# A change to a kernel

A Trainium2 kernel in raw Bass. Each change is traced through the code before it is run; then its result is given, and at the end why.

## The inputs

From the reference program:

~~~python
kernel_name = 'mk_decoder_preln_d1_seqx_r4_4040d3'
~~~

The reference program's inputs, by name, type and shape:

~~~text
x: float32 [16, 128, 256]
ctx_1024: float32 [16, 128, 256]
L0_attn_w_q: float32 [256, 256]
L0_attn_w_k: float32 [256, 256]
L0_attn_w_v: float32 [256, 256]
L0_xattn_Wq: float32 [8, 128, 256]
L0_xattn_bq: float32 [8, 128]
L0_xattn_Wk: float32 [8, 128, 256]
L0_xattn_bk: float32 [8, 128]
L0_xattn_Wv: float32 [8, 128, 256]
L0_xattn_bv: float32 [8, 128]
L0_xattn_Wc: float32 [256, 1024]
L0_xattn_bc: float32 [256]
L0_ffn_rw1: float32 [256, 256]
L0_ffn_rb1: float32 [256]
L0_ffn_rw2: float32 [256, 8]
L0_ffn_rb2: float32 [8]
L0_ffn_ew1: float32 [8, 256, 512]
L0_ffn_eb1: float32 [8, 512]
L0_ffn_ew2: float32 [8, 512, 256]
L0_ffn_eb2: float32 [8, 256]
~~~

## The kernel

This version passes the check below. Parts that the changes do not touch are left out, as marked.

~~~python
from contextlib import ExitStack
import numpy as np
import concourse.bass as bass
from concourse import mybir
F32 = mybir.dt.float32
F16 = mybir.dt.float16
BF16 = mybir.dt.bfloat16
U32 = mybir.dt.uint32
I32 = mybir.dt.int32
ALU = mybir.AluOpType
ACT = mybir.ActivationFunctionType
AX = mybir.AxisListType.X
P = 128
B, L, D = 16, 128, 256
GB = 4
G = B // GB
TOK = GB * L
KC = D // P
# ... lines 19 to 21 left out
E, HID = 8, 512
MC = HID // P
# ... lines 24 to 30 left out
ATTN_SCALE = DOWN * DOWN / float(D) ** 0.5
ROW = 2 * D + 2 * E
def bc(ap, shape):
    return ap.to_broadcast(shape)
class Room:
    def __init__(self, ap):
        self.ap, self.at = ap, 0
    def take(self, a, b):
        view = self.ap[:, self.at:self.at + a * b].rearrange("p (a b) -> p a b", a=a)
        self.at += a * b
        assert self.at <= self.ap.shape[1]
        return view
    def cells(self, n, dt=F32):
        words = -(-n * (2 if dt is F16 else 4) // 4)
        view = self.ap[:, self.at:self.at + words]
        self.at += words
        assert self.at <= self.ap.shape[1]
        return view if dt is F32 else view.bitcast(dt)
    def grid(self, a, b, dt=F32):
        return self.cells(a * b, dt).rearrange("p (a b) -> p a b", a=a)
SLOTS = 3
STEPS = 6
LAG = 3
TILES = (B * L * 2 + E * (P - 1)) // P
TRAIL = 2 * LAG + 2
GATES = 8
# ... lines 57 to 62 stand in the diff
REST = (B * L * 2 - FULL * P + E * (P - 1)) // P
assert FULL + REST == TILES
WORDS_FULL = -(-FULL // STEPS)
WORDS = WORDS_FULL - (-REST // STEPS)
JO, JN = 2 * OLD, 2 * GB
FAR = 16384
SKIP = 8192
RW = ROW // 2
CONSTS = (("before", P), ("iota_p", P), ("iota_t", TILES), ("steps", B), ("less", E * E), ("token", B), ("iota8", E),
          ("ident", P), ("octal", STEPS))
def column(t):
    return t if t < FULL else t - FULL + WORDS_FULL * STEPS
def decoder(nc, a, out):
# ... lines 76 to 80 left out
    picked = nc.dram_tensor("picked", [2 * B * L, D], F32, kind="Internal").ap()
    base = nc.dram_tensor("resid", [B * L, D], F32, kind="Internal").ap()
    split = nc.dram_tensor("split", [P, PARTS, MC, 2, D], F16, kind="Internal").ap()
    with ExitStack() as ctx:
        def sb(name, shape, dt=F32):
            return ctx.enter_context(nc.sbuf_tensor(name, shape, dt))
# ... lines 87 to 90 left out
        eidx, dc, identh = sb("eidx", [P, B, 2]), sb("dc", [P, sum(n for _, n in CONSTS)]), sb("identh", [P, P], F16)
        up_f, up, down = (sb("up_f", [P, E, KC * HID]), sb("up", [P, E, MC, 2, D], F16), sb("down", [P, E, MC, 2, D], F16))
        row = sb("row", [P, GB, ROW], F16)
        ge, gs, g1, g2 = (sb(n, [P, GB]) for n in ("ge", "gs", "g1", "g2"))
        m1, m2 = sb("m1", [P, GB, E]), sb("m2", [P, GB, E])
        room, cols = Room(dc), {}
        for name, n in CONSTS:
            cols[name] = room.cells(n)
        before, iota_p, iota_t, steps, less, token, iota8, ident, octal = (cols[k] for k, _ in CONSTS)
        room = Room(up_f[:].rearrange("p e n -> p (e n)").bitcast(F16))
        w2h, w2l = room.take(KC, 3072), room.take(KC, 3072)
        w1h, w1l = room.take(KC, 768), room.take(KC, 768)
        r1h, r1l = sb("r1h", [P, KC, D], F16), sb("r1l", [P, KC, D], F16)
        wch, wcl = sb("wch", [P, H, D], F16), sb("wcl", [P, H, D], F16)
        rw2s = sb("rw2s", [P, KC, E])
        rb1s, rb1half = sb("rb1s", [P, KC]), sb("rb1half", [P, KC])
        rb2s = sb("rb2s", [P, E])
        bias = sb("bias", [P, 3 * H])
        bcs = sb("bcs", [P, D])
        cst = sb("cst", [P, 2 * P + 5 * P])
        cosT = cst[:, 0:P]
        sinT = cst[:, P:2 * P]
        masks = sb("masks", [P, 5, P], BF16)
        identb = sb("identb", [P, P], BF16)
        still = sb("still", [P, TOK], F16)
        nhalf = sb("nhalf", [P, GB])
        room = Room(up[:, 0:E // 2].rearrange("p e m k d -> p (e m k d)").bitcast(F32))
        cg = room.take(KC, TOK)
        qr, kr, v1 = room.take(KC, TOK), room.take(KC, TOK), room.take(GB, D)
        xn = sb("xn", [P, GB, D])
        room = Room(up[:, E // 2:E].rearrange("p e m k d -> p (e m k d)"))
        xTh, xTl, cTh, cTl = (room.take(KC, TOK) for _ in range(4))
        nh, nl = (room.take(GB, D) for _ in range(2))
        stats, mv = sb("stats", [P, GB, 6]), sb("mv", [P, GB, 2])
        veps, rstd, rstd_up = sb("veps", [P, GB]), sb("rstd", [P, GB]), sb("rstd_up", [P, GB])
        rope = sb("rope", [P, 4, TOK])
        small = sb("small", [P, 2 * GB * P + GB * D])
        room = Room(small)
        p1, pT1, xg = room.take(GB, P), room.take(GB, P), room.take(GB, D)
        mx1, nm1, sum1, inv1 = (sb(n, [P, GB]) for n in ("mx1", "nm1", "sum1", "inv1"))
        room = Room(down[:].rearrange("p e m k d -> p (e m k d)").bitcast(F32))
        kT, qT = room.take(H, TOK), room.take(H, TOK)
        v2 = sb("v2", [P, GB, H * DH])
        p2, pn2, pT2 = (sb(n, [P, 2, 4, P]) for n in ("p2", "pn2", "pT2"))
        nm2, sum2, inv2 = (sb(n, [P, 2, 4]) for n in ("nm2", "sum2", "inv2"))
        outs = sb("outs", [P, B * D])
        room = Room(outs)
        oTh, oTl = (room.cells(2 * H * P, F16).rearrange("p (s h t) -> p s h t", s=2, h=H) for _ in range(2))
        x1, x2 = room.take(GB, D), room.take(GB, D)
        rTh, rTl = sb("rTh", [P, KC, TOK], F16), sb("rTl", [P, KC, TOK], F16)
        xb, th = rope[:, 0:2, :], rope[:, 2:4, :]
        lg, mx8 = sb("lg", [P, GB, E]), sb("mx8", [P, GB, E])
        ix8 = sb("ix8", [P, GB, E], U32)
        gd = sb("gd", [P, GB])
        ixf = sb("ixf", [P, GB, 2])
        raws, halved = sb("raws", [P, 2 * MC * D]), sb("halved", [P, 2 * MC * 2 * D], F16)
        raw = [raws[:, k * MC * D:(k + 1) * MC * D].rearrange("p (m d) -> p m d", m=MC) for k in range(2)]
        halves = [halved[:, k * MC * 2 * D:(k + 1) * MC * 2 * D].rearrange("p (m k d) -> p m k d", m=MC, k=2)
# ... lines 149 to 165 left out
        op_full, op_free = sem("op_full"), sem("op_free")
        TPA, TPB, PJ, SC, OV, OP = 7, 6, 18, (8, 6), 2, 6
# ... lines 168 to 196 left out
        row_out, base_out, up_hi, up_lo = (sem(n) for n in ("row_out", "base_out", "up_hi", "up_lo"))
        up_in, split_up_in, split_in = sem("up_in"), sem("split_up_in"), sem("split_in")
        spare_in, spare_hi, spare_lo = [sem(f"spare_in{q}") for q in range(3)], sem("spare_hi"), sem("spare_lo")
        room = Room(small)
        hot_old, hot_new = room.cells(2 * OLD * E), room.cells(2 * GB * E)
        both = room.grid(B, E, F16)
        over, mixed = room.grid(E, B), room.grid(E, E)
        place_old, place_new, rest = room.grid(OLD, E), room.grid(GB, E), room.grid(OLD, E)
        later = room.grid(OLD, E)
        slot, sloti, ti, ri = room.cells(JO + JN), room.cells(JO + JN, I32), room.cells(JO + JN, I32), room.cells(JO + JN, I32)
        tf, rf = room.cells(JO + JN, F16), room.cells(JO + JN)
        sign, signed = room.cells(B), room.cells(JO + JN)
        inv, mag, size, isneg, iszero, dsum = (room.cells(REST) for _ in range(6))
        texp, digits = room.cells(WORDS * STEPS), room.grid(WORDS, STEPS)
        packed = room.cells(WORDS)
        below = room.grid(REST, E)
# ... lines 213 to 219 stand in the diff
        b1, b2f, b2, b2l = room.cells(E * MC), room.cells(D), room.cells(D, F16), room.cells(D, F16)
        pick = room.cells(E * P, F16)
        hot_t = room.cells((JO + JN) * REST)
        placed = room.cells(2 * B * E)
        room = Room(cst)
        got = [room.cells(RW, U32) for _ in range(SLOTS)]
        room = Room(up_f[:, E // 2:E].rearrange("p e n -> p (e n)"))
        hT = [room.grid(MC, P) for _ in range(BANKS)]
        hTh = [room.grid(MC, P, F16) for _ in range(SLOTS)]
        hTl = [room.grid(MC, P, F16) for _ in range(SLOTS)]
        xt = [room.grid(4, P, F16) for _ in range(SLOTS)]
        room = Room(wch[:].rearrange("p h d -> p (h d)").bitcast(F32))
        ys = [room.cells(D) for _ in range(SLOTS)]
        resid = v2[:].rearrange("p b n -> p (b n)").rearrange("p (b d) -> p b d", b=B)
        z0 = up_f[:, 0:E // 2].rearrange("p e n -> p (e n)").rearrange("p (b d) -> p b d", b=B)
# ... lines 235 to 244 stand in the diff
        RANK_NEW, TABLE_NEW = USE + 8, USE + 9
        small_in, b2_hi, b2_lo, b2_lo_in = (sem(n) for n in ("small_in", "b2_hi", "b2_lo", "b2_lo_in"))
        chain, counted, hot_t_done, pay_done, lanes_done = (
            sem(n) for n in ("chain", "counted", "hot_t_done", "pay_done", "lanes_done"))
        idx_done, dst_done, texp_done, packed_done = (sem(n) for n in ("idx_done", "dst_done", "texp_done", "packed_done"))
        gathered = [sem(f"gathered{s}") for s in range(SLOTS)]
        scattered = [sem(f"scattered{s}") for s in range(SLOTS)]
        tp_full, tp_free, gated = sem("tp_full"), sem("tp_free"), sem("gated")
        h_full, h_kept, ht_full, silu_done, h_hi, h_lo = (
            sem(n) for n in ("h_full", "h_kept", "ht_full", "silu_done", "h_hi", "h_lo"))
        y_full, y_free, y_part = sem("y_full"), sem("y_free"), sem("y_part")
        z0_in, z1_in = ([sem(f"z{k}_in{g}") for g in range(G)] for k in range(2))
        early_done, out_done = sem("early_done"), sem("out_done")
        summed, fin_done, resid_in = sem("summed"), sem("fin_done"), sem("resid_in")
        picked_t = picked.rearrange("(k g p b) d -> k g p b d", k=2, b=GB, g=G)
# ... lines 260 to 262 left out
        def _(sp):
# ... lines 264 to 281 left out
            sp.sem_inc(base_out, 16)
# ... lines 283 to 295 left out
            def tokens(g):
                sp.wait_ge(ov_free, OV * (g - 1) + 2)
                sp.wait_ge(op_free, OP * (g - 1) + 2)
# ... lines 299 to 303 left out
            for r in range(G - 1):
# ... lines 305 to 310 left out
                sp.dma_start(base_t[r], x2[:]).then_inc(base_out, 16)
# ... lines 312 to 327 left out
            sp.dma_start(up[:, 0:E // 2], split[:, E:PARTS]).then_inc(split_up_in, 16)
# ... lines 329 to 336 left out
            sp.dma_start(b2[E:2 * E, :], b2l[0:E, :]).then_inc(b2_lo_in, 16)
            sp.wait_ge(wrow2, G)
            sp.dma_start(rows_t[G - 1], row[:].bitcast(U32)).then_inc(row_out, 16)
            sp.wait_ge(base_done, G + 1)
            sp.dma_start(base_t[G - 1], x2[:]).then_inc(base_out, 16)
            sp.wait_ge(base_out, 16 * G + 16)
# ... lines 343 to 361 stand in the diff
            sp.wait_ge(out_done, 16 * G)
            for s in range(SLOTS):
                sp.wait_ge(scattered[s], 16 * (TILES // SLOTS))
        @block.gpsimd
        def _(pool):
            pool.memset(still[:], 0.0).then_inc(still_set, 1)
            pool.memset(nhalf[:], -0.5).then_inc(nhalf_set, 1)
            pool.memset(euler[:], 2.718281828459045).then_inc(nhalf_set, 1)
# ... lines 370 to 373 left out
            def front(g, r=None):
                for i, dst in enumerate((qr, kr)):
# ... lines 376 to 388 left out
                pool.tensor_tensor(x1[:], x1[:], bcs[:].unsqueeze(1).to_broadcast([P, GB, D]), ALU.add)\
                    .then_inc(x1_bias, 1)
            def back(g, more):
                for n in range(8):
# ... lines 393 to 398 left out
                    for k in (slice(0, 2), slice(2, 4)):
                        pool.tensor_tensor(pn2[:, n % 2, k], p2[:, n % 2, k],
                                           inv2[:, n % 2, k].unsqueeze(2).to_broadcast([P, 2, P]), ALU.mult)\
# ... lines 402 to 409 left out
            def gather(t):
                s = t % SLOTS
                if t >= SLOTS:
                    pool.wait_ge(tp_free, t - SLOTS + 1)
                    pool.wait_ge(gated, t - SLOTS + 1)
                known = B if t >= FULL else OLD
                pool.indirect_dma_start(got[s], None, rows[0:known * L],
                                        bass.IndirectOffsetOnAxis(src_row[:, t:t + 1], 0),
                                        bounds_check=known * L - 1, oob_is_err=False).then_inc(gathered[s], 16)
            def scatter(t):
                s = t % SLOTS
# ... lines 421 to 425 left out
                pool.indirect_dma_start(picked, bass.IndirectOffsetOnAxis(dst_row[:, t:t + 1], 0), ys[s], None,
                                        bounds_check=2 * B * L - 1, oob_is_err=False).then_inc(scattered[s], 16)
# ... lines 428 to 434 left out
            for t in range(SLOTS, TILES):
# ... lines 436 to 439 left out
                if t >= TRAIL:
                    scatter(t - TRAIL)
                if t == CHOOSE + 5:
                    pool.wait_ge(gdiff, G)
                    pool.tensor_tensor(ge[:], euler[:], gd[:], ALU.pow).then_inc(gexp, 1)
                if t == NEW_LANES + 5:
                    pool.wait_ge(hot_t_done, 1)
                    pool.tensor_tensor(pay.rearrange("p (j t) -> p j t", j=JO + JN),
                                       hot_t.rearrange("p (j t) -> p j t", j=JO + JN),
                                       signed.unsqueeze(2).to_broadcast([P, JO + JN, REST]), ALU.mult).then_inc(pay_done, 1)
            def hidden_low(t):
                if t == BODY:
                    pool.wait_ge(h_lo, BODY)
# ... lines 453 to 461 stand in the diff
            def high(k, n, dst, bs=slice(0, GB)):
                act.wait_ge(ln[k]["xn"], n + 1)
                copy(dst, xn[:, bs]).then_inc(ln[k]["hi"], 1)
            def early(g, part):
                if part == 0:
                    act.wait_ge(cg_in, 16 * (g + 1))
                    copy(cTh[:], cg[:], UP).then_inc(c_hi, 1)
# ... lines 469 to 471 left out
            def turned(g):
                act.wait_ge(tpA_full, TPA * g + 1)
                copy(xTh[:], tpA[:].bitcast(F16)).then_inc(tpA_free, 1)
            def project(g, kind, js):
                for j in js:
# ... lines 477 to 480 left out
                    if kind == 1:
                        h0 = 512 * (j % 2)
                        copy(v2[:, j // 2, h0:h0 + 512], pj[s][:], DOWN).then_inc(pj_free[s], 1)
# ... lines 484 to 498 left out
            def part_high(r, k):
# ... lines 500 to 502 left out
                copy(halves[c][:, :, 0, :], raw[c][:], UP).then_inc(part_hi, 1)
            def weights_high(i, q, src):
                act.wait_ge(q, 16)
                copy(w2h[:, :, 1024 * i:1024 * i + 1024], src, UP).then_inc(w2_hi, 1)
            def front(g, r=None, final=False):
                if r is not None:
                    part_high(r, 1)
                for i, (bank_, full, free, use) in enumerate(((ov, ov_full, ov_free, OV * g), (op, op_full, op_free, OP * g))):
                    act.wait_ge(full, use + 1)
                    copy(v1[:, 2 * i:2 * i + 2, :], bank_[:], DOWN).then_inc(free, 1)
# ... lines 513 to 528 left out
                copy(pT1[:], tpA[:]).then_inc(tpA_free, 1)
                if r is not None:
                    act.wait_ge(sc_full[0], SC[0] * r + 7)
                    copy(rTh[:], sc0[:].bitcast(F16)).then_inc(sc_free[0], 1)
# ... lines 533 to 542 left out
                else:
                    act.wait_ge(r_in, 64)
                    copy(r1h[:], r1f, UP).then_inc(r1_hi, 1)
                    copy(rb1half[:], rb1s[:], 0.5).then_inc(r1_hi, 1)
# ... lines 547 to 550 left out
                copy(xTh[:], tpA[:].bitcast(F16)).then_inc(tpA_free, 1)
                if final:
                    spare_high(1)
                if r is None:
                    act.wait_ge(wc_in, 16)
                    copy(wch[:], wcf, UP).then_inc(wc_hi, 1)
# ... lines 557 to 559 left out
            def up_high():
                act.wait_ge(up_in, 16)
                copy(up[:, E // 2, :, 0, :], up_f[:, 0, :].rearrange("p (m d) -> p m d", m=MC), UP).then_inc(up_hi, 1)
            def spare_high(q):
# ... lines 564 to 568 left out
                copy(up[:, SPARE[q], :, 0, :], spare[q].rearrange("p (m d) -> p m d", m=MC), UP).then_inc(spare_hi, 1)
            def back(g, more):
# ... lines 571 to 574 left out
                for n in range(8 + 4):
                    if n >= 4:
                        m = n - 4
                        hh = 4 * (m % 2)
                        if m >= 4:
                            act.wait_ge(op_full, OP * g + 2 + m // 2 - 1)
                        act.wait_ge(pj_full[m % 2], PJ * g + PROJ + m // 2 + 1)
                        copy(oTh[:, (m // 2) % 2, hh:hh + 4, :].rearrange("p a b -> p (a b)"), pj[m % 2][:], MID)\
# ... lines 583 to 592 left out
                    if not more and n == 10:
                        act.wait_ge(small_in, 48)
                        copy(b2, b2f, UP).then_inc(b2_hi, 1)
# ... lines 596 to 601 left out
                    for i in range(4):
                        last = act.activation(p2[:, s, i, :], sc[s][:, i * P:(i + 1) * P], ACT.Exp,
# ... lines 604 to 609 left out
            copy(w1h, w1f, UP).then_inc(w1_hi, 1)
            high(1, 0, nh[:])
            act.wait_ge(cg_in, 16)
            copy(cTh[:], cg[:], UP).then_inc(c_hi, 1)
# ... lines 614 to 625 left out
            def last_turned(h):
                act.wait_ge(tpA_full, TPA * G + h + 1)
                t = slice(h * 2 * P, (h + 1) * 2 * P)
                copy(rTh[:, :, t], tpA[:].bitcast(F16).rearrange("p (c t) -> p c t", c=KC)[:, :, t]).then_inc(tpA_free, 1)
            def last_hidden(h):
                act.wait_ge(ov_full, HIDDEN[h] + KC - 1)
                for m in range(KC):
                    t = slice(h * 2 * P, (h + 1) * 2 * P)
                    act.activation(th[:, m, t], ov[:, m * 2 * P:(m + 1) * 2 * P], ACT.Tanh, bias=rb1half[:, m:m + 1],
# ... lines 635 to 641 stand in the diff
                    act.wait_ge(h_lo, t - BANKS + 1)
                if t in (0, FULL):
                    act.wait_ge(texp_done, (0, FULL).index(t) + 1)
                e = act.value_load(texp_i[0:1, bass.ds(column(t), 1)], min_val=0, max_val=E - 1)
                act.wait_ge(ht_full, t + 1)
                for m in range(MC):
                    last = act.activation(hT[k][:, m, :], ht[k][:, m * P:(m + 1) * P], ACT.Silu,
                                          bias=b1[:, bass.ds(e * MC + m, 1)], scale=DOWN)
                last.then_inc(silu_done, 1)
                n = t + 1 + max(t - BODY, 0)
                act.wait_ge(silu_done, n)
                if t >= SLOTS:
                    act.wait_ge(y_full, t - SLOTS + 1)
                if t < BODY:
                    act.activation(hTh[t % SLOTS][:], hT[k][:], ACT.Copy, scale=MID).then_inc(h_hi, 1)
                else:
                    copy(hT[k][:], hT[k][:], MID).then_inc(silu_done, 1)
                    act.wait_ge(silu_done, n + 1)
                    copy(hTh[t % SLOTS][:], hT[k][:]).then_inc(h_hi, 1)
            act.wait_ge(row_out, 16 * (G - 1) + 16)
            last_high(0)
            take(0)
            take(1)
            last_turned(0)
            def keep_hidden(t):
# ... lines 667 to 673 stand in the diff
                    act.wait_ge(y_free, BODY + 1)
                act.wait_ge(scattered[t % SLOTS], 16 * (t // SLOTS))
                act.wait_ge(y_full, t + 1)
                copy(ys[t % SLOTS], yb[t % BANKS][:, 0:D], gate[t % GATES][:]).then_inc(y_free, 1)
            for t in range(TILES + LAG + 1):
                if t - LAG - 1 >= BODY:
                    weigh_out(t - LAG - 1)
                if BODY <= t < TILES:
                    keep_hidden(t)
                if 0 < t <= TILES:
# ... lines 684 to 686 left out
                if t + 2 < TILES:
# ... lines 688 to 695 left out
        def _(dve):
# ... lines 697 to 734 left out
            def turned(g):
                dve.wait_ge(tpB_full, TPB * g + 1)
                dve.tensor_copy(xTl[:], tpB[:].bitcast(F16)).then_inc(tpB_free, 1)
# ... lines 738 to 746 left out
            def weights_low():
                dve.wait_ge(up_hi, 1)
                dve.scalar_tensor_tensor(out=up[:, E // 2, :, 1, :], in0=up_f[:, 0, :].rearrange("p (m d) -> p m d", m=MC),
                                         scalar=UP, in1=up[:, E // 2, :, 0, :], op0=ALU.mult,
                                         op1=ALU.subtract).then_inc(up_lo, 1)
            def spare_low(q):
                dve.wait_ge(spare_hi, q + 1)
                dve.scalar_tensor_tensor(out=up[:, SPARE[q], :, 1, :], in0=spare[q].rearrange("p (m d) -> p m d", m=MC),
                                         scalar=UP, in1=up[:, SPARE[q], :, 0, :], op0=ALU.mult,
# ... lines 756 to 764 left out
            def last_turned(h):
                dve.wait_ge(tpB_full, TPB * G + h + 1)
                t = slice(h * 2 * P, (h + 1) * 2 * P)
                dve.tensor_copy(rTl[:, :, t], tpB[:].bitcast(F16).rearrange("p (c t) -> p c t", c=KC)[:, :, t])\
# ... lines 769 to 784 left out
            def router_turned(r, u1):
                dve.wait_ge(sc_full[1], u1 + 1)
                dve.tensor_copy(rTl[:], sc1[:].bitcast(F16)).then_inc(sc_free[1], 1)
# ... lines 788 to 795 left out
            def choose(r, bank_, full, free, use):
                dve.wait_ge(full, use + 1)
                dve.scalar_tensor_tensor(out=lg[:], in0=bank_[:, 0:GB * E].rearrange("p (b e) -> p b e", b=GB),
                                         scalar=0.5, in1=rb2s[:].unsqueeze(1).to_broadcast([P, GB, E]),
# ... lines 800 to 811 left out
                iob = iota8.unsqueeze(1).to_broadcast([P, GB, E])
# ... lines 813 to 815 left out
                dve.tensor_copy(eidx[:, bass.ds(r * GB, GB), :], ixf[:]).then_inc(kept, 1)
                dve.tensor_tensor(m1[:], iob, ixf[:, :, 0:1].to_broadcast([P, GB, E]), ALU.is_equal)
                dve.tensor_tensor(m2[:], iob, ixf[:, :, 1:2].to_broadcast([P, GB, E]), ALU.is_equal).then_inc(hot, 1)
# ... lines 819 to 833 left out
            def front(g, r=None, final=False):
# ... lines 835 to 859 left out
                dve.tensor_reduce(mx1[:], sc0[:].rearrange("p (b t) -> p b t", b=GB), AX, ALU.max).then_inc(max1, 1)
# ... lines 861 to 882 left out
                dve.wait_ge(op_free, OP * g + 2)
# ... lines 884 to 893 left out
                dve.tensor_copy(xTl[:], tpB[:].bitcast(F16)).then_inc(tpB_free, 1)
# ... lines 895 to 908 left out
            def done(ins):
                step[0] += 1
                ins.then_inc(chain, 1)
            def settled():
                dve.wait_ge(chain, step[0])
# ... lines 914 to 931 left out
            def prefix(dst, src):
                done(dve.tensor_tensor(mixed, over_experts(src, E), less.rearrange("p (a b) -> p a b", a=E), ALU.mult))
                settled()
                done(dve.tensor_reduce(dst, mixed, AX, ALU.add))
            def slots_of(hot_k, place, first_j, n):
                at = 2 * E * (first_j // 2)
                flat = placed[:, at:at + 2 * n * E]
                done(dve.tensor_tensor(flat.rearrange("p (k c) -> p k c", k=2), hot_k.rearrange("p (k c) -> p k c", k=2),
                                       place.rearrange("p b e -> p (b e)").unsqueeze(1).to_broadcast([P, 2, n * E]), ALU.mult))
                settled()
                done(dve.tensor_reduce(slot[:, first_j:first_j + 2 * n], flat.rearrange("p (j e) -> p j e", e=E), AX, ALU.add))
            def tile_experts(first, tiles, count_, at):
                done(dve.tensor_tensor(last_t, first, tiles, ALU.add))
                settled()
                done(dve.tensor_tensor(below[:, 0:count_, :], over_experts(last_t, count_),
                                       iota_t[:, 0:count_].unsqueeze(2).to_broadcast([P, count_, E]), ALU.is_le))
                settled()
                done(dve.tensor_reduce(texp[:, at:at + count_], below[:, 0:count_, :], AX, ALU.add))
                settled()
                done(dve.tensor_scalar(texp[:, at:at + count_], texp[:, at:at + count_], float(E - 1), None, ALU.min))
            def pack(w0, w1):
# ... lines 953 to 955 left out
                done(dve.tensor_tensor(digits[:, w0:w1, :], texp[:, c].rearrange("p (i s) -> p i s", s=STEPS),
                                       octal.unsqueeze(1).to_broadcast([P, w1 - w0, STEPS]), ALU.mult))
                settled()
                done(dve.tensor_reduce(packed[:, w0:w1], digits[:, w0:w1, :], AX, ALU.add))
                settled()
                dve.tensor_copy(packed_i[:, w0:w1], packed[:, w0:w1]).then_inc(packed_done, 1)
            def lane_rows(j0, j1):
                dve.tensor_tensor(hot_r[:, j0:j1, :], iotah[:].unsqueeze(1).to_broadcast([P, j1 - j0, P]),
                                  rf[:, j0:j1].unsqueeze(2).to_broadcast([P, j1 - j0, P]), ALU.is_equal).then_inc(lanes_done, 1)
# ... lines 965 to 969 left out
            def old_counts():
# ... lines 971 to 973 left out
                done(dve.scalar_tensor_tensor(out=over[:, :, 0:OLD], in0=count.unsqueeze(2).to_broadcast([P, E, OLD]),
                                              scalar=-float(P - 1), in1=steps[:, 0:OLD].unsqueeze(1).to_broadcast([P, E, OLD]),
                                              op0=ALU.add, op1=ALU.is_gt))
                settled()
                done(dve.tensor_reduce(full_n, over[:, :, 0:OLD], AX, ALU.add))
            def old_tiles():
# ... lines 980 to 982 left out
                done(dve.tensor_scalar(quota, full_first, -1.0, float(FULL), ALU.mult, ALU.add))
                settled()
                done(dve.scalar_tensor_tensor(out=used, in0=quota, scalar=0.0, in1=full_n, op0=ALU.max, op1=ALU.min))
                dve.tensor_scalar(first_s, full_first, float(P), None, ALU.mult)
                settled()
                done(dve.tensor_scalar(used_s, used, float(P), None, ALU.mult))
            def old_places():
# ... lines 990 to 992 left out
                dve.tensor_tensor(ends_old[:, 1:G - 1], ranks[:, GB:OLD:GB, E - 1],
                                  used_s[:, E - 1:E].to_broadcast([P, G - 2]), ALU.max)
# ... lines 995 to 997 left out
                dve.scalar_tensor_tensor(out=rest, in0=later, scalar=-float(FAR), in1=ranks, op0=ALU.mult, op1=ALU.add)\
                    .then_inc(ov_free, 1)
                done(dve.scalar_tensor_tensor(out=place_old, in0=later, scalar=float(FAR), in1=place_old, op0=ALU.mult,
# ... lines 1001 to 1006 left out
                dve.tensor_scalar(rest_n, count, -float(FAR), None, ALU.add)
                done(dve.tensor_scalar(off_o, used_s, -1.0, float(FULL * P + FAR), ALU.mult, ALU.add))
            def old_lanes():
# ... lines 1010 to 1020 left out
                done(dve.tensor_tensor(hot_v, iotah[:, 0:FULL].unsqueeze(1).to_broadcast([P, JO, FULL]),
                                       tf[:, c].unsqueeze(2).to_broadcast([P, JO, FULL]), ALU.is_equal))
                settled()
                dve.tensor_tensor(pay[:, 0:JO * FULL].rearrange("p (j t) -> p j t", j=JO), hot_v,
                                  signed[:, c].unsqueeze(2).to_broadcast([P, JO, FULL]), ALU.mult).then_inc(pay_done, 1)
            def sources(use, n, at):
# ... lines 1027 to 1032 left out
                dve.tensor_scalar(src_row[:, at:at + n], mag[:, 0:n], -1.0, 0.0, ALU.add, ALU.max).then_inc(idx_done, 1)
            def targets(n, at):
                dve.tensor_scalar(size[:, 0:n], mag[:, 0:n], -1.0, None, ALU.add)
                dve.tensor_scalar(isneg[:, 0:n], inv[:, 0:n], 0.0, float(B * L), ALU.is_lt, ALU.mult)
                done(dve.tensor_scalar(iszero[:, 0:n], inv[:, 0:n], 0.0, float(SKIP), ALU.is_equal, ALU.mult))
# ... lines 1038 to 1040 left out
                dve.tensor_tensor(dst_row[:, at:at + n], dsum[:, 0:n], iszero[:, 0:n], ALU.add).then_inc(dst_done, 1)
            def new_counts():
# ... lines 1043 to 1045 left out
                done(dve.tensor_tensor(over, left.unsqueeze(2).to_broadcast([P, E, B]),
                                       steps.unsqueeze(1).to_broadcast([P, E, B]), ALU.is_gt))
                settled()
                done(dve.tensor_reduce(left_n, over, AX, ALU.add))
            def new_tiles():
# ... lines 1051 to 1053 left out
                done(dve.scalar_tensor_tensor(out=shift_o, in0=rest_first, scalar=float(P), in1=off_o, op0=ALU.mult, op1=ALU.add))
# ... lines 1055 to 1065 left out
            def new_lanes():
# ... lines 1067 to 1075 left out
                settled()
                dve.tensor_tensor(hot_t.rearrange("p (j t) -> p j t", t=REST),
                                  iotah[:, FULL:TILES].unsqueeze(1).to_broadcast([P, JO + JN, REST]),
                                  tf.unsqueeze(2).to_broadcast([P, JO + JN, REST]), ALU.is_equal).then_inc(hot_t_done, 1)
            def counts_of_ends():
                dve.tensor_copy(ends[:, G - 1:G], place_new[:, 0, E - 1:E])
# ... lines 1082 to 1095 stand in the diff
                dve.scalar_tensor_tensor(out=hTl[s][:], in0=hT[t % BANKS][:], scalar=MID, in1=hTh[s][:], op0=ALU.mult,
# ... lines 1097 to 1103 stand in the diff
                    dve.wait_ge(texp_done, (0, FULL).index(t) + 1)
                e = dve.value_load(texp_i[0:1, bass.ds(column(t), 1)], min_val=0, max_val=E - 1)
                dve.wait_ge(gathered[s], 16 * (t // SLOTS + 1))
                if t >= GATES:
                    dve.wait_ge(y_free, t - GATES + 2)
                dve.tensor_scalar(gate[t % GATES][:], got[s].bitcast(F32)[:, bass.ds(e + D, 1)], MID_DOWN, None,
                                  ALU.mult).then_inc(gated, 1)
            def weigh_out(t):
                s = t % SLOTS
                if t >= SLOTS:
                    dve.wait_ge(scattered[s], 16 * (t // SLOTS))
                dve.wait_ge(y_full, t + 1)
                g, y = gate[t % GATES], yb[t % BANKS]
# ... lines 1117 to 1120 left out
            def back(g, more):
# ... lines 1122 to 1148 left out
                def residual(b, src):
                    if b == 0:
                        dve.wait_ge(x1_bias, g + 1)
                        dve.wait_ge(base_out, 16 * g + 16)
                    dve.wait_ge(op_full, OP * g + 2 + b + 1)
                    dve.scalar_tensor_tensor(out=x2[:, b, :], in0=src[:, 0:D], scalar=MID_DOWN, in1=x1[:, b, :],
                                             op0=ALU.mult, op1=ALU.add).then_inc(op_free, 1)
                for n in range(8 + 5 if more else 8):
# ... lines 1157 to 1160 left out
                    if n < 8:
                        s = n % 2
                        dve.wait_ge(sc_full[s], (SC[0] * g + 1, SC[1] * g)[s] + n // 2 + 1)
                        dve.tensor_reduce(nm2[:, s, :], sc[s][:].rearrange("p (b t) -> p b t", b=4), AX, ALU.max,
# ... lines 1165 to 1200 left out
                if not more:
# ... lines 1202 to 1211 left out
                    dve.wait_ge(op_free, OP * g + 2 + 2)
# ... lines 1213 to 1223 left out
                dve.wait_ge(op_free, OP * (g + 1))
# ... lines 1225 to 1227 left out
            dve.tensor_copy(identh[:], ident).then_inc(ready, 1)
# ... lines 1229 to 1300 left out
            for g in range(G):
                b = slice(g * GB, (g + 1) * GB)
                dve.wait_ge(summed, g + 1)
                dve.wait_ge(z1_in[g], 16)
                dve.tensor_tensor(z0[:, b], z0[:, b], z1[:, b], ALU.add).then_inc(fin_done, 1)
        @block.tensor
        def _(pe):
            def transposes(bankA, bankB, hi, lo, fullA, fullB, lows, n):
                for dst, src, full in ((bankA, hi, fullA), (bankB, lo, fullB)):
# ... lines 1310 to 1312 left out
                    for c in range(KC):
                        for b in range(GB):
                            last = pe.transpose(view[:, c * TOK + b * P:c * TOK + (b + 1) * P],
                                                src(b, c), identh[:])
                    last.then_inc(full, 1)
            def three(out, whi, wlo, xhi, xlo):
                terms = [(c, w, v) for c in range(KC) for w, v in ((whi, xhi), (whi, xlo), (wlo, xhi))]
                for i, (c, w, v) in enumerate(terms):
# ... lines 1321 to 1368 left out
            def front(g, r=None):
# ... lines 1370 to 1376 left out
                first = ((ov, ov_full, ov_free, OV * g), (op, op_full, op_free, OP * g))
                for i, (bank_, full, free, use) in enumerate(first):
# ... lines 1379 to 1396 left out
                pe.matmul(sc0[:], identb[:], masks[:, 0:1, :].to_broadcast([P, 4, P]), start=True, stop=True,
# ... lines 1398 to 1409 left out
                for b in range(GB):
                    last = pe.transpose(tpA[:, b * P:(b + 1) * P], p1[:, b, :], ident)
# ... lines 1412 to 1417 left out
                for i, (bank_, full, free, use) in enumerate(first):
# ... lines 1419 to 1426 left out
                if r is None:
                    pe.wait_ge(wc_in, 16)
                    for h in range(H):
                        last = pe.matmul(sc1[:, 0:D], bias[:, 2 * H + h:2 * H + h + 1].to_broadcast([P, P]), wcf[:, h, :],
# ... lines 1431 to 1438 left out
            def ranks(bs, use_counted, free):
# ... lines 1440 to 1444 left out
                for b in range(n_all):
                    n = n_all - b
                    ins = pe.matmul(ov[:, (b + 1) * E:(n_all + 1) * E].rearrange("p (n e) -> p n e", n=n), onesh[:],
                                    both[:, bs.start + b:bs.start + b + 1, :].to_broadcast([P, n, E]), start=False, stop=True,
                                    skip_group_check=True)
                ins.then_inc(ov_full, 1)
            def table(entries, tiles, paid, lanes, free):
# ... lines 1452 to 1454 left out
                for j in range(entries):
                    ins = pe.matmul(ov[:, 0:tiles], hot_r[:, j, :], pay[:, j * tiles:(j + 1) * tiles],
                                    start=(j == 0), stop=(j == entries - 1))
                ins.then_inc(ov_full, 1)
            def turn(t):
# ... lines 1460 to 1469 stand in the diff
                pe.wait_ge(tpB_free, TPB * g + 2)
                project(g, 2, range(5))
                def turn_quad(m):
                    dst, full, free, use = ((tpA, tpA_full, tpA_free, TPA * g + 3),
                                            (tpB, tpB_full, tpB_free, TPB * g + 2))[m % 2]
                    pe.wait_ge(free, use + m // 2)
                    for i in range(4):
                        if i % 2 == 0:
                            pe.wait_ge(norm2, 16 * g + 2 * m + i // 2 + 1)
                        last = pe.transpose(dst[:, i * P:(i + 1) * P], pn2[:, m % 2, i, :], ident)
                    last.then_inc(full, 1)
                def scores(n):
# ... lines 1482 to 1487 left out
                    pe.matmul(sc[s][:], identb[:],
                              masks[:, 1 + 2 * (n % 2):3 + 2 * (n % 2), :].unsqueeze(2).to_broadcast([P, 2, 2, P]),
# ... lines 1490 to 1498 left out
                for n in range(8 + 4):
# ... lines 1500 to 1524 left out
                    if n in (6, 8, 10, 11):
# ... lines 1526 to 1534 left out
                        else:
                            pe.wait_ge(op_free, OP * g + 2 + b)
                        for h in range(H):
                            for k, (o, w) in enumerate(((oTh, wch), (oTl, wch), (oTh, wcl))):
# ... lines 1539 to 1560 left out
            def last_rows(h):
# ... lines 1562 to 1564 left out
                for dst, at, full in ((tpA, 0, tpA_full), (tpB, D, tpB_full)):
                    if at == D:
                        pe.wait_ge(ln[3]["lo"], G + h)
                    view = dst[:].bitcast(F16)
                    for c in range(KC):
                        for b in range(HALVES[h].start, HALVES[h].stop):
                            last = pe.transpose(view[:, c * TOK + b * P:c * TOK + (b + 1) * P],
                                                row[:, b, at + c * P:at + (c + 1) * P], identh[:])
# ... lines 1573 to 1589 left out
                last.then_inc(ov_full, 1)
            LOAD_AT = 4
            down_rows = down[:].rearrange("p e m k d -> p (e m k d)")
            next_turn = ctx.enter_context(pe.register("next_turn"))
            def load(i):
                pe.reg_load(next_turn, packed_i[0:1, i:i + 1])
# ... lines 1596 to 1615 stand in the diff
                q, y = t % SLOTS, yb[t % BANKS]
                pe.wait_ge(h_lo, t + 1)
                if t >= BODY:
                    pe.wait_ge(y_free, t)
                for m in range(MC) if t >= BODY else ():
                    at = e * (2 * MC * D) + m * 2 * D
                    for h, w in ((hTh, 0), (hTh, D), (hTl, 0)):
                        pe.matmul(y[:, 0:D], h[q][:, m, :], down_rows[:, bass.ds(at + w, D)],
                                  start=(m == 0 and h is hTh and w == 0), stop=False, skip_group_check=True)
                for m in range(MC) if t < BODY else ():
                    at = e * (2 * MC * D) + m * 2 * D
                    pe.matmul(y[:], hTh[q][:, m, :], down_rows[:, bass.ds(at, 2 * D)],
                              start=(m == 0), stop=False, skip_group_check=True)
                    pe.matmul(y[:, 0:D], hTl[q][:, m, :], down_rows[:, bass.ds(at, D)],
                              start=False, stop=False, skip_group_check=True)
                pe.matmul(y[:, 0:D], pick[:, bass.ds(e * P, P)], b2, start=False, stop=True,
# ... lines 1632 to 1637 left out
            before, own = None, experts()
            last_rows(0)
            pe.wait_ge(up_lo, 1)
            pe.wait_ge(spare_lo, 3)
            pe.wait_ge(split_up_in, 16)
            for t in range(TILES + LAG):
# ... lines 1644 to 1654 stand in the diff
                    pe.wait_ge(split_in, 64)
                    pe.wait_ge(b2_lo_in, 16)
                if t >= LAG:
                    old = column(t - LAG) % STEPS
                    same = t >= TILES or column(t) // STEPS == column(t - LAG) // STEPS
                    second_layer(t - LAG, (own if same else before)[old])
                if k == LOAD_AT and column(t) // STEPS + 1 < WORDS and t < TILES:
# ... lines 1662 to 1664 left out
                if t + 2 < TILES:
# ... lines 1666 to 1673 left out
                    last_logits()
                if t == NEW_COUNTS:
                    ranks(slice(OLD, B), 2, LOGITS)
                if t == NEW_LANES + 3:
                    table(JO + JN, REST, 2, JO // 8 + 1, RANK_NEW)
def extra_data(np, n, data):
# ... lines 1680 to 1686 stand in the diff
    data["eb1"] = n["L0_ffn_eb1"].reshape(E, MC, P).transpose(2, 0, 1).reshape(P, E * MC)
    data["pick_expert"] = np.repeat(np.tile(16.0 * np.eye(E), (2, 1)), P, axis=1).astype(np.float16)
    data["pick_expert"] = np.concatenate([data["pick_expert"], np.zeros((P - 2 * E, E * P), np.float16)])
    data["eb2"] = np.concatenate([n["L0_ffn_eb2"], np.zeros((P - E, D), n["L0_ffn_eb2"].dtype)])
    data["disp"] = np.concatenate([
        (p[:, None] < p[None, :]).astype(f), row(p), row(np.arange(TILES)), row(P * np.arange(B)),
        row((np.arange(E)[None, :] < np.arange(E)[:, None]).reshape(-1)),
        (P * np.arange(B)[None, :] + p[:, None] + 1).astype(f), row(np.arange(E)), np.eye(P, dtype=f),
        row(float(E) ** np.arange(STEPS))], axis=1)
# ... lines 1696 to 1710 left out
def kernel(**inputs):
# ... lines 1712 to 1714 left out
    def chunks(a):
        return a.reshape(KC, P, -1).transpose(1, 0, 2)
    n = {k: np.asarray(v) for k, v in inputs.items()}
    wq, wk, wv = n["L0_attn_w_q"], n["L0_attn_w_k"], n["L0_attn_w_v"]
    data = {
        "x": n["x"],
        "ctx": n["ctx_1024"].reshape(G, TOK, KC, P).transpose(0, 3, 2, 1),
        "w1": chunks(np.concatenate([wq[0::2], wq[1::2], wk[0::2], wk[1::2], wv], axis=0).T),
        "w2": chunks(np.concatenate([n["L0_xattn_" + w].reshape(H * DH, D) for w in ("Wk", "Wv", "Wq")], axis=0).T),
        "wc": n["L0_xattn_Wc"].T.reshape(H, DH, D).transpose(1, 0, 2),
# ... lines 1725 to 1727 left out
        "rb1": n["L0_ffn_rb1"].reshape(KC, P).T,
# ... lines 1729 to 1742 left out
~~~

## The check

Each version is built for the chip and then run in the instruction-level simulator with its race detector on. The run must end, and the outputs must be finite and agree with the reference within bounds. A version can fail by a data race, a semaphore race, a deadlock, NaN or inf, wrong values, a read of memory that it has not written, or a refusal by the build. The simulator fills memory that was never written with NaN and refuses most reads of bytes that still belong to an earlier tile.

## Change 1, to the kernel above

~~~diff
--- before.py
+++ after.py
@@ -57,6 +57,7 @@
 TAIL = 4
 BODY = TILES - TAIL
 BANKS = 2
+TURNED = MC // 2
 OLD = B - GB
 CHOOSE, NEW_COUNTS, NEW_LANES = 3, 6, 8
 FULL = -(-(OLD * L * 2 - E * (P - 1)) // P)
@@ -213,7 +214,7 @@
         pay = room.cells((JO + JN) * REST, F16)
         (count, full_n, full_first, quota, used, used_s, first_s, open_, off_o, off_n, rest_n, rest_first, last_t, shift_o,
          shift_n, left, left_n) = (room.cells(E) for _ in range(17))
-        sooner, sooner_n = room.grid(G + 1, TILES // SLOTS), room.cells(G + 1)
+        sooner, sooner_n = sb("sooner", [P, (G + 1) * SLOTS, TILES // SLOTS]), sb("sooner_n", [P, (G + 1) * SLOTS])
         ends, ends_old = room.cells(G + 1), room.cells(G - 1)
         hot_r = raws[:].bitcast(F16).rearrange("p (j n) -> p j n", n=P)
         room = Room(halved[:].bitcast(F32))
@@ -235,10 +236,10 @@
         z1 = outs[:].rearrange("p (b d) -> p b d", b=B)
         beforeh, onesh, iotah = (sb(n, [P, P], F16) for n in ("beforeh", "onesh", "iotah"))
         gate = [sb(f"gate{s}", [P, 1]) for s in range(GATES)]
-        pre = [p2[:, k].rearrange("p a b -> p (a b)") for k in range(BANKS)]
+        pre = [p2[:, k, 0:TURNED].rearrange("p a b -> p (a b)") for k in range(BANKS)]
         src_row, dst_row = sb("src_row", [P, TILES], U32), sb("dst_row", [P, TILES], U32)
         texp_i, packed_i = sb("texp_i", [P, WORDS * STEPS], I32), sb("packed_i", [P, WORDS], I32)
-        early_i, euler = sb("early_i", [P, G + 1], I32), sb("euler", [P, GB])
+        early_i, euler = sb("early_i", [P, (G + 1) * SLOTS], I32), sb("euler", [P, GB])
         tp, hb, ht, yb = sc0, (pj0, pj1), (op, sc1), (tpA, tpB)
         USE = OV * G
         RANK_OLD, TABLE_OLD, HIDDEN, LOGITS = USE + 1, USE + 2, (USE + 3, USE + 5), USE + 7
@@ -343,19 +344,18 @@
             sp.dma_start(resid.rearrange("p (g b) d -> p g b d", b=GB),
                          base.rearrange("(g p b) d -> p g b d", b=GB, g=G)).then_inc(resid_in, 16)
             sp.wait_ge(early_done, 1)
+            early_n = [[sp.value_load(early_i[0:1, k * SLOTS + s:k * SLOTS + s + 1], min_val=16, max_val=16 * (TILES // SLOTS))
+                        for s in range(SLOTS)] for k in range(G + 1)]
             def scattered_for(k):
-                n = sp.value_load(early_i[0:1, k:k + 1], min_val=16, max_val=16 * (TILES // SLOTS))
                 for s in range(SLOTS):
-                    sp.wait_ge(scattered[s], n)
+                    sp.wait_ge(scattered[s], early_n[k][s])
             scattered_for(0)
             for g in range(G):
                 sp.dma_start(z0[:, g * GB:(g + 1) * GB], picked_t[0, g]).then_inc(z0_in[g], 16)
-            for g in range(G - 1):
+            sp.wait_ge(base_out, 16 * G + 16)
+            for g in range(G):
                 scattered_for(g + 1)
                 sp.dma_start(z1[:, g * GB:(g + 1) * GB], picked_t[1, g]).then_inc(z1_in[g], 16)
-            scattered_for(G)
-            sp.wait_ge(base_out, 16 * G + 16)
-            sp.dma_start(z1[:, (G - 1) * GB:], picked_t[1, G - 1]).then_inc(z1_in[G - 1], 16)
             for g in range(G):
                 sp.wait_ge(fin_done, g + 1)
                 sp.dma_start(out_t[g], z0[:, g * GB:(g + 1) * GB]).then_inc(out_done, 16)
@@ -453,9 +453,11 @@
                 pool.wait_ge(h_hi, t + 1)
                 pool.tensor_tensor(hTl[t % SLOTS][:], hT[t % BANKS][:], hTh[t % SLOTS][:], ALU.subtract).then_inc(h_lo, 1)
             for t in range(TILES - TRAIL, TILES):
-                if t >= TILES - TRAIL + 2 and t - 2 + TAIL < TILES:
-                    hidden_low(t - 2 + TAIL)
                 scatter(t)
+                if t in (BODY - 2, BODY - 1):
+                    hidden_low(t + 2)
+                if t in (BODY - 1, BODY):
+                    hidden_low(t + 3)
         @block.scalar
         def _(act):
             copy = lambda out, in_, scale=1.0: act.activation(out, in_, ACT.Copy, scale=scale)
@@ -635,7 +637,8 @@
                                    scale=0.5 * DOWN).then_inc(last_tanh, 1)
             def take(t):
                 act.wait_ge(tp_full, t + 1)
-                copy(xt[t % SLOTS][:].rearrange("p a b -> p (a b)"), tp[:].bitcast(F16)[:, 0:4 * P]).then_inc(tp_free, 1)
+                copy(xt[t % SLOTS][:].rearrange("p (j c) t -> p j c t", j=2),
+                     tp[:].bitcast(F16)[:, 0:4 * P].rearrange("p (j t c) -> p j c t", j=2, c=KC)).then_inc(tp_free, 1)
             def silu(t):
                 k = t % BANKS
                 if t >= BANKS:
@@ -667,7 +670,7 @@
                 if t == BODY:
                     act.wait_ge(h_kept, BODY)
                 act.wait_ge(h_full, t + 1)
-                copy(pre[t % BANKS], hb[t % BANKS][:]).then_inc(h_kept, 1)
+                copy(pre[t % BANKS], hb[t % BANKS][:, 0:TURNED * P]).then_inc(h_kept, 1)
             def weigh_out(t):
                 if t == BODY:
                     act.wait_ge(gated, TILES)
@@ -1082,14 +1085,17 @@
                 dve.tensor_scalar(ends[:, G:G + 1], last_t[:, E - 1:E], float(P), float(FULL * P), ALU.mult, ALU.add)
                 done(dve.tensor_scalar(ends[:, 0:G - 1], ends_old, shift_o[:, E - 1:E], -float(FAR), ALU.add, ALU.add))
                 settled()
-                done(dve.scalar_tensor_tensor(out=sooner, in0=iota_t.rearrange("p (n s) -> p n s", s=SLOTS)[:, :, 0].unsqueeze(1)
-                                              .to_broadcast([P, G + 1, TILES // SLOTS]), scalar=float(P),
-                                              in1=ends.unsqueeze(2).to_broadcast([P, G + 1, TILES // SLOTS]),
-                                              op0=ALU.mult, op1=ALU.is_lt))
-                settled()
-                done(dve.tensor_reduce(sooner_n, sooner, AX, ALU.add))
-                settled()
-                dve.tensor_scalar(early_i[:], sooner_n, 16.0, 16.0, ALU.mult, ALU.max).then_inc(early_done, 1)
+                for s in range(SLOTS):
+                    last = dve.scalar_tensor_tensor(out=sooner[:, s:(G + 1) * SLOTS:SLOTS], scalar=float(P),
+                                                    in0=iota_t.rearrange("p (n s) -> p n s", s=SLOTS)[:, :, s].unsqueeze(1)
+                                                    .to_broadcast([P, G + 1, TILES // SLOTS]),
+                                                    in1=ends.unsqueeze(2).to_broadcast([P, G + 1, TILES // SLOTS]),
+                                                    op0=ALU.mult, op1=ALU.is_lt)
+                done(last)
+                settled()
+                done(dve.tensor_reduce(sooner_n[:], sooner[:], AX, ALU.add))
+                settled()
+                dve.tensor_scalar(early_i[:], sooner_n[:], 16.0, 16.0, ALU.mult, ALU.max).then_inc(early_done, 1)
             def hidden_low(t):
                 s = t % SLOTS
                 dve.wait_ge(h_hi, t + 1)
@@ -1097,7 +1103,7 @@
                                          op1=ALU.subtract).then_inc(h_lo, 1)
             def keep_hidden(t):
                 dve.wait_ge(h_full, t + 1)
-                dve.tensor_copy(pre[t % BANKS], hb[t % BANKS][:]).then_inc(h_kept, 1)
+                dve.tensor_copy(pre[t % BANKS], hb[t % BANKS][:, 0:TURNED * P]).then_inc(h_kept, 1)
             def take(t):
                 s = t % SLOTS
                 if t in (0, FULL):
@@ -1460,10 +1466,9 @@
                 s = t % SLOTS
                 pe.wait_ge(gathered[s], 16 * (t // SLOTS + 1))
                 pe.wait_ge(tp_free, t)
-                g = got[s].bitcast(F16)
-                v = tp[:].bitcast(F16)
-                for j in range(4):
-                    ins = pe.transpose(v[:, j * P:(j + 1) * P], g[:, j * P:(j + 1) * P], identh[:])
+                g = got[s].bitcast(F32)
+                for j in range(2):
+                    ins = pe.transpose(tp[:, j * P:(j + 1) * P], g[:, j * P:(j + 1) * P], ident)
                 ins.then_inc(tp_full, 1)
             def back(g, more):
                 pe.wait_ge(tpA_free, TPA * g + 3)
@@ -1596,20 +1601,29 @@
             def experts():
                 w = pe.snap(next_turn, min_val=0, max_val=E ** STEPS - 1)
                 return [(w >> (3 * k)) & (E - 1) for k in range(STEPS)]
-            up_chunks = up[:].rearrange("p e m k d -> p (e m) k d")
+            up_rows = up[:].rearrange("p e m k d -> p (e m k d)")
             def first_layer(t, e):
                 b = hb[t % BANKS]
                 if t < 1 or t == TILES - 1:
                     pe.wait_ge(tp_free, t + 1)
                 for c in range(KC):
                     for i, (w, x) in enumerate(((0, c), (0, KC + c), (1, c))):
-                        ins = pe.matmul(b[:], xt[t % SLOTS][:, x, :], up_chunks[:, bass.ds(e * MC + 2 * c, 2), w, :],
+                        at = e * (2 * MC * D) + (2 * c * 2 + w) * D
+                        ins = pe.matmul(b[:, 0:TURNED * P], xt[t % SLOTS][:, x, :], up_rows[:, bass.ds(at, TURNED * P)],
                                         start=(c == 0 and i == 0), stop=(c == KC - 1 and i == 2))
                 ins.then_inc(h_full, 1)
+                if t >= BANKS:
+                    pe.wait_ge(silu_done, t - BANKS + 1)
+                for m in range(TURNED, MC):
+                    for c in range(KC):
+                        for i, (w, x) in enumerate(((0, c), (0, KC + c), (1, c))):
+                            at = e * (2 * MC * D) + ((c * HID + m * P) // D * 2 + w) * D + m * P % D
+                            pe.matmul(ht[t % BANKS][:, m * P:(m + 1) * P], up_rows[:, bass.ds(at, P)],
+                                      xt[t % SLOTS][:, x, :], start=(c == 0 and i == 0), stop=(c == KC - 1 and i == 2))
             def turn_hidden(t):
                 k = t % BANKS
                 pe.wait_ge(h_kept, t + 1)
-                for m in range(MC):
+                for m in range(TURNED):
                     ins = pe.transpose(ht[k][:, m * P:(m + 1) * P], pre[k][:, m * P:(m + 1) * P], ident)
                 ins.then_inc(ht_full, 1)
             def second_layer(t, e):
@@ -1644,11 +1658,13 @@
                 k = column(t) % STEPS
                 if k == 0 and 0 < t < TILES:
                     before, own = own, experts()
-                if t < TILES:
-                    first_layer(t, own[k])
+                if t == 0:
+                    pe.wait_ge(op_free, OP * G - 1)
                 if t == 1:
                     pe.wait_ge(op_free, OP * G)
                     pe.wait_ge(sc_free[1], SC[1] * (G - 1) + 4)
+                if t < TILES:
+                    first_layer(t, own[k])
                 if 1 <= t <= TILES:
                     turn_hidden(t - 1)
                 if t == LAG:
@@ -1680,7 +1696,7 @@
     f = np.float32
     p = np.arange(P)
     row = lambda v: np.tile(np.asarray(v, f), (P, 1))
-    up_w = n["L0_ffn_ew1"].reshape(E, KC, P, HID).transpose(2, 0, 1, 3).reshape(P, E, KC * HID)
+    up_w = n["L0_ffn_ew1"].reshape(E, P, KC, HID).transpose(1, 0, 2, 3).reshape(P, E, KC * HID)
     down_w = n["L0_ffn_ew2"].reshape(E, MC, P, D).transpose(2, 0, 1, 3).reshape(P, E, MC * D)
     data["staged"] = np.concatenate([down_w, up_w[:, 0:E // 2]], axis=1).reshape(P, PARTS, MC, D)
     data["late"] = up_w[:, E // 2:E]
~~~

### Trace

1. Hunks in order.
 - `TURNED = MC // 2` = 2.
 - `sooner`, `sooner_n` leave `small` for their own tensors; `early_i` grows from 5 to 15 words.
 - `pre` narrows to 256 columns of `p2`.
 - SP loads 15 values up front and waits per slot; the `base_out` wait moves above the z1 loop.
 - Pool issues `hidden_low` at other places among the last scatters.
 - `take` de-interleaves `tp` into `xt`; both `keep_hidden` copy 256 columns.
 - DVE builds `sooner` with three instructions.
 - `turn` transposes two fp32 blocks.
 - `first_layer` puts 256 hidden columns in `hb` and writes blocks m = 2, 3 straight into `ht` = (`op`, `sc1`); it adds a `silu_done` wait.
 - `turn_hidden` does two blocks.
 - An `op_free` wait appears at t = 0.
 - `up_w` is reordered.

2. Constants. TILES = (4096+1016)//128 = 39, BODY = 35, FULL = 17, REST = 22, TILES//SLOTS = 13, TRAIL = 8. `sooner` is 15×13×4 = 780 bytes, `sooner_n` 60, `early_i` 40 more: under 1 KiB, so no sum is formed.

3. Is the feature order consistent? Word q of block j holds halves 2q and 2q+1, since D = 256 halves is 128 words: j = 0 is hi, j = 1 is lo. `"p (j t c) -> p j c t"` puts feature 2q+c at `xt[q, 2j+c, t]`. Weights use `reshape(E, P, KC, HID)`, feature p·2+c on partition p. They agree. A transpose writes its input dtype uncast by the Trainium skill's PSUM page, so the packed pairs keep their bits in transpose mode. `got` is 264 words, and 256 are read.

4. Are the weight offsets right? For e, c, w the first part starts at `(2 * c * 2 + w) * D`, which is piece 2c, half w, 256 wide: hidden 0..255. The direct part for m = 2 gives piece 2c+1 offset 0, and m = 3 offset 128. With lhsT = weights [feature, 128 hidden] and rhs = `xt` [feature, tokens], the output is [hidden, tokens], as `silu` reads it. Shapes are 128×128, fp16, output inside one bank.

5. Do the accumulation groups in `ht` disturb each other? m = 2 closes before m = 3 starts, and `turn_hidden` writes m = 0, 1 one iteration later. `start` clears bits of the bank and no data, so finished sums stay. `ht_full` comes from the later transposes; MATMULs complete in program order, so it covers the direct blocks too.

6. Does `xt` survive the later reads? `take(t+3)` waits `tp_full`, raised by `turn(t+3)`, which the PE issues after `first_layer(t)`. Ordered. `hb` for t is free because `turn_hidden(t-2)` waited `h_kept` ≥ t-1.

7. At t = 0 the direct part writes `op` after `op_free` ≥ 23, one short of 24. Which bank the last residual reads sits in left-out lines (1526 to 1534 and 1213 to 1223); no finding rests on it. At t = 1, `sc1` is covered by the two waits now placed before `first_layer`.

8. SP. Row k·3+s of `sooner` is filled by the slice `s:(G+1)*SLOTS:SLOTS`; the count of tiles 3n+s with 128·(3n+s) below `ends[k]` is at most 13, so at most 208, which matches `max_val`. Waiting `scattered[s]` for that count is exact, and a same-slot scatter cannot start earlier because the `ys` rewrite waits `scattered`. The `base_out` value 16·G+16 was already awaited before the `resid` load. Fifteen held values need registers; the Trainium skill does not say how many exist.

9. Pool tail. The order becomes scatter(33), low(35), scatter(34), low(36), low(37), scatter(35), low(38). low(37) needs silu(37), which needs `h_lo` ≥ 36: low(35) supplies it. scatter(35) needs second_layer(35), `h_lo` ≥ 36: supplied. silu(38) needs `h_lo` ≥ 37, from low(36). No cycle appears.

10. The new reuse guard: `pe.wait_ge(silu_done, t - BANKS + 1)`. Does that value always stand for silu(t-2)? For t = 2 it is 1, after silu(0). For t = 20 it is 19, after silu(18). However, for t ≥ BODY `silu` increments twice: the Silu, then `copy(hT[k][:], hT[k][:], MID).then_inc(silu_done, 1)`. After silu(34) the count is 35. silu(35) makes 36 and its copy 37; silu(36) makes 38, as `n = t + 1 + max(t - BODY, 0)` gives for t = 36.

11. Apply this to t = 37: the wait is 36, silu(35), correct. At t = 38 the wait is 37, which the copy of tile 35 meets. The Silu of tile 36 reads `ht[0]`, the bank the direct part of `first_layer(38)` writes at columns 256..511. Its completion is value 38.

12. Can another line order them? `first_layer(38)` also waits `tp_free` ≥ 39, i.e. take(38). ACT's `t + 2 < TILES` branch fits take(38) at t = 36, while `0 < t <= TILES` fits silu(t-1), so silu(36) at t = 37, after take(38); the calls themselves are in left-out lines 684 to 695, but the bounds fit only this pairing. PE iteration 37 waited `h_kept` ≥ 37 and, in second_layer(34), `h_lo` ≥ 35, both about earlier tiles. turn_hidden(36) only starts silu(36). `y_free` and second_layer(35) come after `first_layer(38)`. Before the change the bank's next writer was turn_hidden(38), behind `h_kept` ≥ 39, which ACT raises in keep_hidden(38) after silu(36). The direct write comes earlier and loses that order.

13. The consequence is a PE write into PSUM bank `ht[0]` against an ACT read of the same bank and columns, with no wait joining them. By the Trainium skill's PSUM page such a bank needs a semaphore guard, since hardware does not arbitrate. Whether silu(36) happens to finish first depends on timing.

14. Weighing. Layout, offsets, SP counts and Pool order hold. The finding is the last tile's guard, short by one because `silu_done` counts twice from tile 35; the missing order exists on every schedule. A bad `op_free` value at t = 0 would be the same kind but is not shown. The expected failure is a data race on the `op` bank at tile 38.

Verdict before the run: it fails with a data race (chance of passing: 14 in 100).

### Result

The version failed with a data race.

~~~text
PsumBankConflict: PSUM bank conflict (core 0): PE WRITE(op) and the earlier Activation READ(op) both use PSUM bank 7, partitions 0-31, and nothing orders them: the earlier instruction is Activation instruction #562 and engine PE is only synchronized with Activation instructions through #557.
Prior Instruction I-3085 : ACT Activation out=[dt.float32@up_f_set+4480:[[8192, 128], [1, 128]]] in=[dt.float32@op_set+384:[[512, 128], [1, 128]], dt.float32@halved_set:R[Activation_tmp_3083][[2048, 128], [1, 1]], 0.0000152587890625, 0] func=ActivationFunctionType.Silu  update:S[silu_done]++1
Current Instruction I-11657 :  PE Matmult out=[dt.float32@op_set+256:[[512, 128], [1, 128]]] in=[dt.float16@up_f_set+14336:[[16384, 128], [1, 128]], dt.float16@up_set:R[PE_tmp_11655][[16384, 128], [1, 128]]] start_tensor_calc=True stop_tensor_calc=False tile_size=(128, 128) tile_position=(0, 0) 
~~~

## Trying a fix

Steps 10 to 12 found this: `PE WRITE(op)` at `op_set+256` is the m = 2 block of tile 38, and Activation #562 is silu(36)'s last Silu. PE is ordered only through #557, take(38). The new guard must ask for 38.

~~~diff
--- before.py
+++ after.py
@@ -1614,5 +1614,5 @@
                 ins.then_inc(h_full, 1)
                 if t >= BANKS:
-                    pe.wait_ge(silu_done, t - BANKS + 1)
+                    pe.wait_ge(silu_done, t - BANKS + 1 + max(t - BANKS - BODY, 0))
                 for m in range(TURNED, MC):
                     for c in range(KC):
~~~

Only tile 38 changes: 37 becomes 38, the completion of silu(36), so its reads of `op` precede the direct write. No cycle shows: silu(36) needs turn_hidden(36) and keep_hidden(37), both fed in PE iteration 37, and hidden_low(34). The later increment, 39, follows 38 on the same engine. What remains is code the run had not reached: the z1 loads with per-slot counts, the Pool tail and the values. These look sound, so a pass is likely. Chance of passing: 87 in 100.

The patched version passed the check.

The pass confirms the wait of 38 at tile 38: the patch cures the fault, though it was not run on a chip. It holds the direct blocks of tile 38, and the PE work after them, until the last Silu of tile 36 has completed. Naming #557 as take(38) leans on left-out lines 684 to 695, and no printed line shows which code "the run had not reached". The other hunks, such as the Pool tail, were not tested alone.

## Why change 1 failed

The deciding rule, stated by the message and by the Trainium skill's PSUM page, is that accesses of two engines to one bank and quadrant must be ordered. Before the change, `h_kept` gave that order for the first write of tile 38 into `ht`.

By that page the chip does not arbitrate: an overlapping PE write and ScalarE read raise `PSUM_COLLISION` and may return wrong data. A direct write that lands wholly before the read would hand silu(36) the columns of tile 38.

The trace in hindsight. The forecast was right. Steps 10 to 13 decided it: the double increment, the wait of 37 against the needed 38, and the bank `op`; recounted, these hold.

Steps 6 and 12 leaned on left-out lines for the placing of `turn`, `take` and `silu`. The message bears out step 12's conclusion, since the PE was not synchronized with the read it names.

The doubt of step 7, `pe.wait_ge(op_free, OP * G - 1)` at t = 0, stands unchanged in the patched version, as do the fifteen loaded values of step 8. The check accepts both; the lines that would settle step 7 are not printed.

To carry over. When a change adds a wait on an existing semaphore, list every increment of it and recount the threshold at the tiles where the count per tile changes, here the last ones. When a direct write comes ahead of a guarded one, check that the new wait, or another line that still comes before it, orders it after the earlier accesses.
